# A change to a kernel

A Trainium2 kernel in raw Bass. Each change is traced through the code before it is run; then its result is given, and at the end why.

## The inputs

From the reference program:

~~~python
kernel_name = 'mk_gnn_preln_d4_gnn_r32_31c725'
~~~

The reference program's inputs, by name, type and shape:

~~~text
x: float32 [3125, 64]
src: int32 [100000]
dst: int32 [100000]
edge_attr_4: float32 [100000, 4]
edge_type_8: int32 [100000]
edge_weight1: float32 [100000, 1]
L0_gnn_W: float32 [64, 64]
L0_gnn_a: float32 [128]
L1_gnn_WM: float32 [4, 128, 64]
L1_gnn_bM: float32 [4, 64]
L1_gnn_WU: float32 [4, 1216, 64]
L1_gnn_bU: float32 [4, 64]
L1_gnn_gamma_t: float32 [4, 64]
L1_gnn_beta_t: float32 [4, 64]
L1_gnn_Wmix: float32 [4, 64, 64]
L1_gnn_bmix: float32 [4, 64]
L1_gnn_gamma_o: float32 [4, 64]
L1_gnn_beta_o: float32 [4, 64]
L2_gnn_W1: float32 [8, 64, 64]
L2_gnn_Q1: float32 [8, 64, 4]
L2_gnn_K1: float32 [8, 64, 4]
L2_gnn_b1: float32 [64]
L2_gnn_W2: float32 [8, 64, 64]
L2_gnn_Q2: float32 [8, 64, 4]
L2_gnn_K2: float32 [8, 64, 4]
L2_gnn_b2: float32 [64]
L3_gnn_weight: float32 [8, 64, 64]
L3_gnn_h_bias: float32 [64]
L3_gnn_loop_weight: float32 [64, 64]
~~~

## The kernel

This version passes the check below. Parts that the changes do not touch are left out, as marked.

~~~python
import concourse.bass as bass
from concourse import mybir
from contextlib import ExitStack
f32, i32, bf16 = mybir.dt.float32, mybir.dt.int32, mybir.dt.bfloat16
ALU, ACT, AX = mybir.AluOpType, mybir.ActivationFunctionType, mybir.AxisListType
P = 128
N = 3125
T = 25
NP = P * T
E = 100000
C = 784
BIGB, SMALLB = 28, 14
EP = P * C
F = 64
REL = 8
LAYERS = 4
FULL = N // T
BIG = 1.0e30
G = 4
GROUPS = [range(k, min(k + G, T)) for k in range(0, T, G)]
FIFTH = T // 5
PICK = 3
OWN = SMALLB - PICK
GPICK = 7
RING = 5
NO_EDGE = 1 << 20
ROUND = 12582912.0
class Steps:
    def __init__(self, eng, sem):
        self.eng, self.sem, self.n = eng, sem, 0
    def add(self, ins):
        ins.then_inc(self.sem, 1)
        self.n += 1
        return self.n
    def wait(self, n=None):
        self.eng.wait_ge(self.sem, self.n if n is None else n)
    def do(self, ins):
        self.add(ins)
        self.wait()
    def reset(self):
        if self.n:
            self.wait()
            self.eng.sem_clear(self.sem)
            self.n = 0
class Attention:
    def __init__(self, heads, rels):
        self.H, self.R = heads, rels
        self.D = F // heads
        self.D1 = self.D + 1
        self.A = heads * self.D1
        self.W = self.A + heads
        self.GW = F + heads
        self.QW = rels * heads
GAT, RGAT = Attention(1, 1), Attention(4, REL)
PNA_W = 4 * F
PNA_M = 3 * F
def pairs(b):
    return C // (2 * b)
def gnn(nc, t):
    ctx = ExitStack()
    with ctx:
        def sb(name, shape, dt=f32):
            return ctx.enter_context(nc.sbuf_tensor(name, shape, dt))
        def sem(name):
            return ctx.enter_context(nc.semaphore(name))
        def dram(name, shape, dt=f32):
            return nc.dram_tensor(name, shape, dt).ap()
# ... lines 68 to 77 left out
        X = sb("X", [P, T, F])
        Hn = sb("Hn", [P, T, F])
        Bn = sb("Bn", [P, T, F])
        Y = sb("Y", [P, T, F])
        Z = sb("Z", [P, T, F])
        gath = sb("gath", [P, 2, BIGB, F + 4])
        Bd = gath[:, :, :, :].rearrange("p h j w -> p (h j w)")[:, 0:T * F].rearrange("p (t f) -> p t f", t=T)
# ... lines 85 to 100 left out
        onehot = sb("onehot", [P, BIGB, REL])
# ... lines 102 to 107 left out
        QN = sb("QN", [P, T, 32])
        tab = sb("tab", [P, 2, REL * (F + 4)])
        XT = sb("XT", [P, 2, 512])
        ident = sb("ident", [P, P])
# ... lines 112 to 125 left out
        rden = sb("rden", [P, T])
# ... lines 127 to 148 left out
        fc = sb("fc", [P, F])
        wrel = [sb(f"wrel{k}", [F, REL * F + F]) for k in range(3)]
        wgat = sb("wgat", [F, F + 2])
        agat = sb("agat", [F, 2])
        wk = sb("wk", [F, 2, REL, 8])
        wT = sb("wT", [F, F])
        wm = sb("wm", [F, LAYERS, 2, F])
        bm = sb("bm", [P, LAYERS * F])
        wm_now = sb("wm_now", [F, 2, F])
        bm_now = sb("bm_now", [P, F])
        wu0 = sb("wu0", [F, F])
        wu = sb("wu", [P, 3, 3, F])
        wmix = sb("wmix", [F, F])
        par = sb("par", [P, 6, F])
        brow = sb("brow", [P, 3, F])
        dsti = nodes[:, 0:C].bitcast(i32)
        prevd = nodes[:, C:2 * C].bitcast(i32)
        dstf = nodes[:, 2 * C:3 * C]
        prevf = nodes[:, 3 * C:4 * C]
        qf = nodes[:, 4 * C:5 * C]
        tf = nodes[:, 5 * C:6 * C]
        HQ, HT = BIGB * P, BIGB * T
# ... lines 171 to 179 left out
        ZN = C * RGAT.QW // 7
# ... lines 181 to 183 left out
        def run_rows(w, b):
            return rows[:, 0:2 * b * w].rearrange("p (h j w) -> p h j w", h=2, j=b)
        def node_rows(w):
            return nodes[:, 0:T * w].rearrange("p (t w) -> p t w", t=T)
        def messages(w, b):
            return msgs[:, 0:2 * b * w].rearrange("p (h j w) -> p h j w", h=2, j=b)
        def dst_scores(qw):
            return qx[:, 0:2 * BIGB * qw].rearrange("p (h j w) -> p h j w", h=2, j=BIGB)
        spare = gath[:, :, :, :].rearrange("p h j w -> p (h j w)")
        PAIR = 2 * PICK * P
        near_src = spare[:, T * F:T * F + PAIR].bitcast(i32)
        near = spare[:, T * F + PAIR:T * F + PAIR + PAIR // 2].bitcast(bf16)
        tab_flat = tab[:, :, :].rearrange("p k w -> p (k w)")
        ring = [(qx if k < 3 else tab_flat)[:, k % 3 * PAIR // 2:(k % 3 + 1) * PAIR // 2].bitcast(bf16)
                for k in range(RING)]
# ... lines 199 to 205 left out
        GEDGES = GPICK * P
# ... lines 207 to 213 left out
        psT = [ctx.enter_context(nc.psum_tensor(f"psT{k}", [P, 512], f32)) for k in range(2)]
        psO = [ctx.enter_context(nc.psum_tensor(f"psO{k}", [P, 512], f32)) for k in range(2)]
        psS = [ctx.enter_context(nc.psum_tensor(f"psS{k}", [P, 512], f32)) for k in range(2)]
        psR = ctx.enter_context(nc.psum_tensor("psR", [P, 512], f32))
        psH = ctx.enter_context(nc.psum_tensor("psH", [P, 512], f32))
        picked = psH[:, 0:2 * PICK * F].rearrange("p (h x) -> p h x", h=2)
        x_in = sem("x_in")
        loads_in = sem("loads_in")
        weights_in = sem("weights_in")
# ... lines 223 to 225 left out
        xt_ready = sem("xt_ready")
        product_done = sem("product_done")
        evacuated = sem("evacuated")
# ... lines 229 to 272 left out
        nodes_in = {k: [sem(f"{k}_nodes_in{g}") for g in range(5 if k == "pna" else 1)] for k in names}
# ... lines 274 to 281 left out
        def meet(eng, who):
            eng.sem_inc(arrived, 1)
            eng.wait_ge(go[who], 1)
            eng.sem_clear(go[who])
        def meet_sp(sp):
            sp.wait_ge(arrived, 4)
            sp.sem_clear(arrived)
            for s in stage_sems:
                sp.sem_clear(s)
            for s in go.values():
                sp.sem_inc(s, 1)
        def cols(b, h, n):
            return bass.ds((b * 2 + h) * n, n)
        def bc(ap, shape):
            return ap.to_broadcast(shape)
        block = ctx.enter_context(nc.Block())
        @block.sync
        def _(sp):
            def load(dst, src, signal=loads_in):
                sp.dma_start(dst, src).then_inc(signal, 16)
# ... lines 302 to 322 left out
            def store_node_tables(table, w, bank_q=None, qw=0):
                tv = table.rearrange("(p t r) w -> p t (r w)", p=P, t=T)
                for s in range(T):
                    sp.wait_ge(evacuated, s + 1)
                    sp.dma_start(tv[:, s, :], tab[:, s % 2, 0:REL * w]).then_inc(tab_stored[s % 2], 16)
                if bank_q is not None:
                    sp.dma_start(bank_q.rearrange("(p t) w -> p t w", p=P), QN[:, :, 0:qw]).then_inc(table_stored, 16)
# ... lines 330 to 344 left out
            sp.dma_start(gat_table.rearrange("(p t) w -> p t w", p=P), gat_rows).then_inc(table_stored, 16)
            sp.dma_start(gat_q.rearrange("(p t) w -> p (t w)", p=P), s4[:, :]).then_inc(table_stored, 16)
            zr = rgat_spread.rearrange("(p c) w -> p (c w)", p=P)
            for k in range(0, C * 32, ZN):
                sp.dma_start(zr[:, k:k + ZN], zeros).then_inc(zero_filled, 16)
            for l in range(LAYERS):
                load(wm[:, l], t["L1_gnn_WM"][l].rearrange("(k f) n -> f k n", k=2), weights_in)
            load(bm[:, :], t["L1_gnn_bM"].rearrange("l f -> (l f)").partition_broadcast(P), weights_in)
            for k in range(2):
                n = str(k + 1)
                load(wrel[k][:, 0:REL * F].rearrange("f (r n) -> f r n", r=REL),
                     t["L2_gnn_W" + n].rearrange("r f n -> f r n"), weights_in)
                load(wk[:, k, :, 0:4], t["L2_gnn_K" + n].rearrange("r f n -> f r n"), weights_in)
# ... lines 358 to 368 left out
            with sp.Fori(0, LAYERS) as layer:
                one = bass.ds(layer, 1)
                wuv = t["L1_gnn_WU"][one, :, :].rearrange("l r n -> (l r) n")
                load(wu0[:, :], wuv[0:F, :])
                for g in range(3):
                    load(wu[:, :, g, :], wuv[F + g * 6 * F:F + (g + 1) * 6 * F, :].rearrange("(k p) n -> p k n", p=P))
                load(wmix[:, :], t["L1_gnn_Wmix"][one, :, :].rearrange("l f n -> (l f) n"))
                for k, nm in enumerate(("bU", "gamma_t", "beta_t", "bmix", "gamma_o", "beta_o")):
                    load(par[:, k, :], t["L1_gnn_" + nm][one, :].rearrange("l f -> (l f)").partition_broadcast(P))
                sp.wait_ge(table_ready, 1)
                sp.dma_start(pna_table.rearrange("(p t) w -> p t w", p=P), Y[:, :, :]).then_inc(table_stored, 16)
                edge_pass(PNA_W, SMALLB)
                meet_sp(sp)
# ... lines 382 to 391 left out
        def _(pool):
            steps = Steps(pool, pool_steps)
            def fetch(dst, table, idx, signal, bound):
                pool.indirect_dma_start(dst, None, table, bass.IndirectOffsetOnAxis(ap=idx, axis=0),
                                        bounds_check=bound, oob_is_err=False).then_inc(signal, 16)
            def put(table, src, idx, signal, bound):
                pool.indirect_dma_start(table, bass.IndirectOffsetOnAxis(ap=idx, axis=0), src, None,
                                        bounds_check=bound, oob_is_err=False).then_inc(signal, 16)
            def block_rows(table, idx, rows_of, landed, bound, n, own, b, h):
                nc.gpsimd.tensor_copy(idx_now[:, h, 0:own], idx[:, bass.ds((b * 2 + h) * n, own)]).then_inc(idx_ready, 1)
                pool.wait_ge(idx_ready, b * 2 + h + 1)
                pool.sem_inc(gathering, 1)
                for j in range(own):
                    fetch(rows_of(h, j), table, idx_now[:, h, j:j + 1], landed[h], bound)
            def first_pair(*a):
                for h in range(2):
                    block_rows(*a, 0, h)
            def other_pairs(*a):
                with pool.Fori(1, pairs(a[-2])) as b:
                    for h in range(2):
                        pool.wait_ge(rows_free, b * 2 + h - 1)
                        pool.sem_inc(gathering, 1)
                        block_rows(*a, b, h)
            def fix_and_nodes(w, n, key):
                for h in range(2):
                    pool.wait_ge(runs_stored[h], 16 * pairs(n))
                fetch(fixed[:, 0:w], runs[w], fix_i[:, 0:1], fix_in[key], EP - 1)
                pool.wait_ge(fixed_ready, 1)
                put(runs[w], fixed[:, 0:w], fix_i[:, 0:1], fix_out[key], EP - 1)
                return node_rows(w)
            def fetch_nodes(w, key):
                ns = node_rows(w)
                sems = nodes_in[key]
                for s in range(T):
                    fetch(ns[:, s, :], runs[w], end_i[:, s:s + 1], sems[s * len(sems) // T], EP)
# ... lines 427 to 489 left out
        def _(pe):
            def transposes(src, k, slots):
                if k >= 2:
                    pe.wait_ge(xt_ready, k - 1)
                for i, s in enumerate(slots):
                    last = nc.tensor.transpose(psT[k % 2][0:F, i * P:(i + 1) * P], src[:, s, :], ident[:, :])
                last.then_inc(transposed, 1)
            def group_products(src, rhs, n, k0):
                for g in range(len(GROUPS) + 1):
                    if g < len(GROUPS):
                        transposes(src, k0 + g, GROUPS[g])
                    if g >= 1:
                        k = k0 + g - 1
                        pe.wait_ge(xt_ready, k + 1)
                        if k >= 2:
                            pe.wait_ge(evacuated, k - 1)
                        for i, s in enumerate(GROUPS[g - 1]):
                            last = nc.tensor.matmul(psO[k % 2][:, i * n:(i + 1) * n], XT[0:F, k % 2, i * P:(i + 1) * P],
                                                    rhs, start=True, stop=True)
                        last.then_inc(product_done, 1)
            def relation_products(w):
                pe.wait_ge(operands_ready, 1)
                transposes(Hn, 0, GROUPS[0])
                for g, slots in enumerate(GROUPS):
                    if g + 1 < len(GROUPS):
                        transposes(Hn, g + 1, GROUPS[g + 1])
                    pe.wait_ge(xt_ready, g + 1)
                    for i, s in enumerate(slots):
                        if s >= 2:
                            pe.wait_ge(evacuated, s - 1)
                        lhs = XT[0:F, g % 2, i * P:(i + 1) * P]
                        nc.tensor.matmul(psO[s % 2][:, 0:REL * F], lhs, w[:, 0:REL * F], start=True, stop=True)
                        nc.tensor.matmul(psS[s % 2][:, 0:F], lhs, w[:, REL * F:], start=True, stop=True).then_inc(
                            product_done, 1)
            def pick_rows(units, n, w, hots, of, none):
                pe.wait_ge(parts_ready, 1)
                with pe.Fori(0, units) as b:
                    pe.wait_ge(picked_free, b + 1)
                    nc.tensor.matmul(psH[:, 0:n * w], none[:, 0:P], none, start=True, stop=False)
                    for s in range(T):
                        pe.wait_ge(onehot_ready, b * T + s + 1)
                        for c in range(n):
                            for part in of:
                                last = nc.tensor.matmul(psH[:, c * w:(c + 1) * w], hots[s % RING][:, c * P:(c + 1) * P],
                                                        part[:, s, :], start=False, stop=False)
                        last.then_inc(onehot_used, 1)
                    nc.tensor.matmul(psH[:, 0:n * w], none[:, 0:P], none, start=False, stop=True).then_inc(picked_done, 1)
            def total(k):
                pe.wait_ge(sum_ready, k)
                nc.tensor.matmul(psR[:, 0:F], realp[:, :], fa[:, :], start=True, stop=True).then_inc(sum_done, 1)
            def carry_attention(a, k):
                last = run_rows(a.W, BIGB)[:, 1, BIGB - 1, 0:a.A]
                pe.wait_ge(sum_ready, k + 1)
                nc.tensor.transpose(psT[0][0:a.A, 0:P], before_c[:, 0:a.A], ident[:, :])
                nc.tensor.transpose(psT[0][0:a.A, P:2 * P], last, ident[:, :]).then_inc(sum_done, 1)
                pe.wait_ge(sum_ready, k + 2)
                nc.tensor.transpose(psO[0][:, 0:a.A], cD[0:a.A, 0:P], ident[0:a.A, 0:a.A])
                nc.tensor.transpose(psO[0][:, P:P + a.A], cA[0:a.A, 0:P], ident[0:a.A, 0:a.A]).then_inc(sum_done, 1)
# ... lines 548 to 556 left out
            with pe.Fori(0, pairs(BIGB)) as b:
                for h in range(2):
                    pe.wait_ge(oh_ready, b * 2 + h + 1)
                    for j in range(BIGB):
                        last = nc.tensor.matmul(psH[:, 0:T], oh_q[:, h, :, j], oh_t[:, h, :, j], start=False, stop=False)
                    last.then_inc(oh_used, 1)
            nc.tensor.matmul(psH[:, 0:T], zl, zr, start=False, stop=True).then_inc(sum_done, 1)
            pe.wait_ge(sum_ready, 2)
            nc.tensor.matmul(psS[0][:, 0:1], upper[:, :], col1[:, :], start=True, stop=True).then_inc(sum_done, 1)
            pe.wait_ge(sum_ready, 3)
            nc.tensor.matmul(psS[1][:, 0:P], cB[:, :], ident[:, :], start=True, stop=True).then_inc(sum_done, 1)
            for k in range(2):
                pe.wait_ge(sum_ready, 4 + 2 * k)
                for r in range(REL):
                    last = nc.tensor.transpose(psR[0:F, r * F:(r + 1) * F], wrel[k][:, r * F:(r + 1) * F], ident[0:F, 0:F])
                last.then_inc(sum_done, 1)
                pe.wait_ge(sum_ready, 5 + 2 * k)
                for r in range(REL):
                    last = nc.tensor.matmul(psS[0][0:F, 8 * r:8 * (r + 1)], wT8[:, r * F:(r + 1) * F], wk[:, k, r, :],
                                            start=True, stop=True)
                last.then_inc(sum_done, 1)
            pick_rows(pairs(BIGB) * 2, GPICK, GAT.GW, ring_g, parts_g, nothing_g)
            carry_attention(GAT, 7)
            meet(pe, "pe")
            NG = len(GROUPS)
            with pe.Fori(0, LAYERS) as layer:
                pe.wait_ge(operands_ready, 1)
                group_products(Hn, wm_now[:, :, :].rearrange("f k n -> f (k n)"), 2 * F, 0)
                pick_rows(pairs(SMALLB), 2 * PICK, F, ring, parts, nothing)
                pe.wait_ge(sum_ready, 1)
                last = run_rows(PNA_W, SMALLB)[:, 1, SMALLB - 1, :]
                nc.tensor.transpose(psT[0][:, 0:P], last[:, 0:P], ident[:, :])
                nc.tensor.transpose(psT[1][:, 0:P], last[:, P:2 * P], ident[:, :]).then_inc(sum_done, 1)
                pe.wait_ge(sum_ready, 2)
                nc.tensor.transpose(psO[0][:, 0:P], cA[:, 0:P], ident[:, :])
                nc.tensor.transpose(psO[0][:, P:2 * P], cD[:, 0:P], ident[:, :]).then_inc(sum_done, 1)
                for s in range(T + 1):
                    if s < T:
                        k = NG + s
                        if s % FIFTH == 0:
                            pe.wait_ge(act_done, s // FIFTH + 1)
                        pe.wait_ge(xt_ready, k - 1)
                        for i in range(3):
                            nc.tensor.transpose(psT[k % 2][:, i * P:(i + 1) * P], feats[:, s, i * P:(i + 1) * P], ident[:, :])
                        nc.tensor.transpose(psT[k % 2][0:F, 3 * P:4 * P], Hn[:, s, :], ident[:, :]).then_inc(transposed, 1)
                    if s >= 1:
                        k = NG + s - 1
                        pe.wait_ge(xt_ready, k + 1)
                        pe.wait_ge(evacuated, k - 1)
                        for i in range(3):
                            nc.tensor.matmul(psO[k % 2][:, 0:3 * F], XT[:, k % 2, i * P:(i + 1) * P],
                                             wu[:, i, :, :].rearrange("p g n -> p (g n)"), start=(i == 0), stop=False)
                        nc.tensor.matmul(psO[k % 2][:, 0:F], XT[0:F, k % 2, 3 * P:4 * P], wu0[:, :], start=False,
                                         stop=True).then_inc(product_done, 1)
                total(3)
                total(4)
                pe.wait_ge(operands_ready, 2)
                group_products(Y, wmix[:, :], F, NG + T)
                total(5)
                total(6)
                meet(pe, "pe")
            for k in range(2):
                relation_products(wrel[k])
                carry_attention(RGAT, 0)
                meet(pe, "pe")
            relation_products(wrel[2])
            pe.wait_ge(sum_ready, 1)
            nc.tensor.transpose(psT[0][0:F, 0:P], run_rows(F, SMALLB)[:, 1, SMALLB - 1, :], ident[:, :]).then_inc(sum_done, 1)
            pe.wait_ge(sum_ready, 2)
            nc.tensor.transpose(psO[0][:, 0:F], cD[0:F, 0:P], ident[0:F, 0:F]).then_inc(sum_done, 1)
        @block.scalar
        def _(act):
            asked = [0]
            def func(out, in_, fn, **kw):
                asked[0] += 1
                act.wait_ge(act_asked, asked[0])
                nc.scalar.activation(out, in_, fn, **kw).then_inc(act_done, 1)
            def end():
                asked[0] = 0
                meet(act, "act")
            def group_copies(k0, per_slot=False):
                for g, slots in enumerate(GROUPS):
                    k, n = k0 + g, len(slots) * P
                    act.wait_ge(transposed, k + 1)
                    if k >= 2:
                        act.wait_ge(product_done, G * (g - 1) if per_slot else k - 1)
                    nc.scalar.copy(XT[0:F, k % 2, 0:n], psT[k % 2][0:F, 0:n]).then_inc(xt_ready, 1)
            def layer_norm():
                func(s1[:, :], s2[:, :], ACT.Sqrt)
            def load_near(u, src, table):
                act.dma_start(src, t[table][bass.ds(u, 1), :].rearrange("b e -> (b e)").partition_broadcast(P)).then_inc(
                    near_in, 16)
            def next_near(u, out, src, table):
                act.wait_ge(near_in, u * 16 + 16)
                nc.scalar.activation(out, src, ACT.Identity, bias=first_node[:, 0:1]).then_inc(near_ready, 1)
                act.wait_ge(near_ready, u + 1)
                act.sem_inc(gathering, 1)
                load_near(u + 1, src, table)
            def edge_attention(a, picks=False):
                mv = messages(a.A, BIGB)
                near_of = (near_g, near_src_g, "gat_near")
# ... lines 658 to 686 left out
            edge_attention(GAT, True)
            func(Z[:, :, :], Z[:, :, :], ACT.Exp)
            layer_norm()
            end()
            NG = len(GROUPS)
            with act.Fori(0, LAYERS) as layer:
                group_copies(0)
                mv = messages(PNA_M, SMALLB)
                def messages_of(rows_, b, h, some):
                    nc.scalar.activation(mv[:, h, some, 0:F], rows_, ACT.Copy, scale=-1.0).then_inc(msgs_ready, 1)
                    nc.scalar.activation(mv[:, h, some, F:2 * F], rows_, ACT.Copy).then_inc(msgs_ready, 1)
                    nc.scalar.activation(mv[:, h, some, 2 * F:], rows_, ACT.Square).then_inc(msgs_ready, 1)
                def gathered_messages(b, h):
                    act.wait_ge(msgs_free, b * 2 + h + 1)
                    act.sem_inc(gathering, 1)
                    now = slice(h * SMALLB, (h + 1) * SMALLB)
                    nc.scalar.activation(cont_now[:, now], cont[:, cols(b, h, SMALLB)], ACT.Copy).then_inc(msgs_ready, 1)
                    nc.scalar.activation(negs_now[:, now], start[:, cols(b, h, SMALLB)], ACT.Copy,
                                         scale=-BIG).then_inc(msgs_ready, 1)
                    act.wait_ge(rows_in["pna"][h], (layer * pairs(SMALLB) + b + 1) * 16 * OWN)
                    messages_of(landing[h], b, h, slice(0, OWN))
                    act.wait_ge(msgs_ready, (b * 2 + h) * 8 + 5 + 3 * h)
                    act.sem_inc(rows_free, 1)
                def picked_messages(b, h):
                    messages_of(picked[:, h].rearrange("p (j f) -> p j f", j=PICK), b, h, slice(OWN, SMALLB))
                def pair_messages(b, more):
                    gathered_messages(b, 0)
                    if more:
                        act.wait_ge(onehot_ready, b * T + T)
                        next_near(b + 1, *near_of)
                    act.wait_ge(picked_done, b + 1)
                    picked_messages(b, 0)
                    act.wait_ge(msgs_free, b * 2 + 2)
                    picked_messages(b, 1)
                    act.wait_ge(msgs_ready, b * 16 + 11)
                    act.sem_inc(picked_free, 1)
                    gathered_messages(b, 1)
# ... lines 724 to 730 left out
                pair_messages(last, False)
                act.wait_ge(near_in, 16 * (last + 2))
                for s in range(T + 1):
                    if s < T:
# ... lines 735 to 738 left out
                        act.wait_ge(transposed, k + 1)
                        act.wait_ge(product_done, k - 1)
                        nc.scalar.copy(XT[:, k % 2, 0:3 * P], psT[k % 2][:, 0:3 * P])
                        nc.scalar.copy(XT[0:F, k % 2, 3 * P:], psT[k % 2][0:F, 3 * P:]).then_inc(xt_ready, 1)
                    if s >= 1:
                        act.wait_ge(product_done, NG + s)
                        nc.scalar.copy(Y[:, s - 1, :], psO[(NG + s - 1) % 2][:, 0:F]).then_inc(base_ready, 1)
                func(fb[:, :], fc[:, :], ACT.Sqrt)
                group_copies(NG + T)
                func(fb[:, :], fc[:, :], ACT.Sqrt)
                end()
            for k in range(2):
                if k == 0:
                    layer_norm()
                group_copies(0, per_slot=True)
# ... lines 754 to 759 left out
        def _(dve):
            st = Steps(dve, dve_steps)
            V = nc.vector
            asked, sums = [0], [0]
            def tt(out, a, b, op):
                st.do(V.tensor_tensor(out, a, b, op))
            def ts(out, a, x, op, y=None, op1=None):
                if y is None:
                    st.do(V.tensor_scalar(out, a, x, None, op))
                else:
                    st.do(V.tensor_scalar(out, a, x, y, op, op1))
            def copy(out, a):
                st.do(V.tensor_copy(out, a))
            def ask(wait=True):
                asked[0] += 1
                dve.sem_inc(act_asked, 1)
                if wait:
                    dve.wait_ge(act_done, asked[0])
            def ask_pe(wait=True):
                sums[0] += 1
                dve.sem_inc(sum_ready, 1)
                if wait:
                    dve.wait_ge(sum_done, sums[0])
            def end():
                st.reset()
                asked[0] = sums[0] = 0
                meet(dve, "dve")
            def over_t(x, w=F):
                return bc(x.unsqueeze(2), [P, x.shape[1], w])
            def over_f(x):
                return bc(x.unsqueeze(1), [P, T, F])
            def layer_norm():
                st.do(V.tensor_reduce(s3[:, :], X[:, :, :], AX.X, ALU.add))
                ts(s3[:, :], s3[:, :], 1.0 / F, ALU.mult)
                tt(Hn[:, :, :], X[:, :, :], over_t(s3[:, :]), ALU.subtract)
                tt(Z[:, :, :], Hn[:, :, :], Hn[:, :, :], ALU.mult)
                st.do(V.tensor_reduce(s2[:, :], Z[:, :, :], AX.X, ALU.add))
                ts(s2[:, :], s2[:, :], 1.0 / F, ALU.mult, 1e-5, ALU.add)
                ask()
                st.do(V.reciprocal(s3[:, :], s1[:, :]))
                tt(Hn[:, :, :], Hn[:, :, :], over_t(s3[:, :]), ALU.mult)
                ts(Hn[:, :, :], Hn[:, :, :], 0.0, ALU.max)
            def batch_norm(buf, gamma, beta):
                def sum_of(of):
                    st.do(V.tensor_reduce(fa[:, :], of.rearrange("p t f -> p f t"), AX.X, ALU.add))
                    ask_pe()
                sum_of(buf)
                ts(fb[:, :], psR[:, 0:F], 1.0 / N, ALU.mult)
                tt(buf, buf, over_f(fb[:, :]), ALU.subtract)
                tt(Z[:, :, :], buf, buf, ALU.mult)
                sum_of(Z[:, :, :])
                ts(fc[:, :], psR[:, 0:F], 1.0 / N, ALU.mult, 1e-5, ALU.add)
                ask()
                st.do(V.reciprocal(fb[:, :], fb[:, :]))
                tt(fb[:, :], fb[:, :], gamma, ALU.mult)
                tt(buf, buf, over_f(fb[:, :]), ALU.mult)
                tt(buf, buf, over_f(beta), ALU.add)
            def block_masks(b, h, n, extra=None):
                st.add(V.tensor_copy(cont_now[:, 0:n], cont[:, cols(b, h, n)]))
                st.add(V.tensor_scalar(negs_now[:, 0:n], start[:, cols(b, h, n)], -BIG, None, ALU.mult))
                if extra is not None:
                    st.add(V.tensor_copy(extra_now[:, 0:n], extra[:, cols(b, h, n)]))
                st.wait()
            def finish_block(h):
                st.wait()
                dve.sem_inc(block_done[h], 1)
                st.reset()
            def one_hot(hots, of, u, s):
                dve.wait_ge(onehot_used, u * T + s + 1)
                V.tensor_scalar(hots[s % RING], of, float(s), None, ALU.is_equal).then_inc(onehot_ready, 1)
            def split(of, table, rest):
                copy(of[0], table)
                tt(rest, table, of[0], ALU.subtract)
                copy(of[1], rest)
                tt(rest, rest, of[1], ALU.subtract)
                copy(of[2], rest)
            def scan(out, data0, data1, initial, op0, op1):
                return V.tensor_tensor_scan(out, data0, data1, initial, op0, op1)
            def evacuate(k0, n, take):
                for g, slots in enumerate(GROUPS):
                    k = k0 + g
                    dve.wait_ge(product_done, k + 1)
                    take(slice(slots[0], slots[-1] + 1), psO[k % 2][:, 0:len(slots) * n].rearrange(
                        "p (s n) -> p s n", n=n))
                    st.wait()
                    dve.sem_inc(evacuated, 1)
            def edge_attention(a, key, picks=0):
# ... lines 847 to 856 left out
                st.reset()
                def attend(b, h, hots=False):
                    u = b * 2 + h + 1
                    block_masks(b, h, n, etyf if a.R > 1 else None)
# ... lines 861 to 976 left out
            def take_gat(sl, ps):
                st.add(V.tensor_copy(gat_rows[:, sl, :], ps[:, :, 0:GAT.GW]))
                st.add(V.tensor_copy(s4[:, sl], ps[:, :, GAT.GW]))
# ... lines 980 to 994 left out
            def floor_of(x, step):
                ts(x, x, 0.5, ALU.add, 1.0 / step, ALU.mult)
                ts(x, x, -0.5, ALU.add)
                ts(x, x, ROUND, ALU.add)
                ts(x, x, -ROUND, ALU.add)
# ... lines 1000 to 1065 left out
            ts(first_node[:, :], first_node[:, :], -float(T), ALU.mult)
            st.do(V.memset(nothing_g, 0.0))
            split(parts_g, gat_rows, nodes[:, 6 * C:6 * C + T * GAT.GW].rearrange("p (t w) -> p t w", t=T))
            dve.sem_inc(parts_ready, 1)
            dve.sem_inc(onehot_used, RING)
            dve.sem_inc(msgs_free, 2)
            dve.wait_ge(weights_in, 16 * (5 + 8 + 3))
            sums[0] = 5
            for k in range(2):
                ask_pe()
                copy(wT8, psR[0:F, :])
                ask_pe()
                small = psS[0][0:F, 0:8 * REL].rearrange("f (r w) -> f r w", r=REL)
# ... lines 1079 to 1088 left out
            tt(X[:, :, :], X[:, :, :], Y[:, :, :], ALU.add)
            layer_norm()
            end()
            NG = len(GROUPS)
            with dve.Fori(0, LAYERS) as layer:
                st.add(V.tensor_copy(bm_now[:, :], bm[:, bass.ds(layer * F, F)]))
                copy(wm_now[:, :, :], wm[:, bass.ds(layer, 1), :, :].rearrange("f l k n -> f (l k) n"))
                dve.sem_inc(operands_ready, 1)
                def take_pna(sl, ps):
                    n = sl.stop - sl.start
                    st.add(V.tensor_copy(Y[:, sl, :], ps[:, :, 0:F]))
                    tt(Bn[:, sl, :], ps[:, :, F:2 * F], bc(bm_now[:, :].unsqueeze(1), [P, n, F]), ALU.add)
                evacuate(0, 2 * F, take_pna)
# ... lines 1102 to 1117 left out
                def block_pair(b, one_hots):
# ... lines 1119 to 1121 left out
                    for h in range(2):
# ... lines 1123 to 1125 left out
                        for j in range(n):
# ... lines 1127 to 1131 left out
                            if j:
                                st.wait(st.n - 1)
                            st.add(V.scalar_tensor_tensor(rv[:, h, j, 2 * F:], before[:, 2 * F:],
                                                          cont_now[:, h * n + j:h * n + j + 1], mv[:, h, j, F:], ALU.mult, ALU.add))
# ... lines 1136 to 1147 left out
                st.do(scan(cD[:, 1:], contT[:, :], psT[1][:, 0:P], 0.0, ALU.mult, ALU.add))
                ask_pe()
                dve.wait_ge(fix_in["pna"], layer * 16 + 16)
                st.add(V.tensor_tensor(fixed[:, 0:2 * F], psO[0][:, 0:P], fixed[:, 0:2 * F], ALU.max))
                tt(fixed[:, 2 * F:], psO[0][:, P:2 * P], fixed[:, 2 * F:], ALU.add)
                dve.sem_inc(fixed_ready, 1)
                dve.wait_ge(loads_in, 16 * 11)
                ts(par[:, 0, :], par[:, 0, :], 1.0 / float(N) ** 0.5, ALU.mult)
                def aggregates(g):
                    sl = slice(g * FIFTH, (g + 1) * FIFTH)
                    nmax, amax, asum, asq = (node_rows(PNA_W)[:, sl, k * F:(k + 1) * F] for k in range(4))
                    mean, mx, mn, _, var, s_ = (feats[:, sl, k * F:(k + 1) * F] for k in range(6))
                    dve.wait_ge(nodes_in["pna"][g], (layer + 1) * 16 * FIFTH)
                    st.add(V.tensor_tensor(Z[:, sl, :], asum, over_t(rden[:, sl]), ALU.mult))
                    st.add(V.tensor_tensor(var, asq, over_t(rden[:, sl]), ALU.mult))
                    tt(s_, asum, Bd[:, sl, :], ALU.add)
                    tt(Z[:, sl, :], Z[:, sl, :], Z[:, sl, :], ALU.mult)
                    st.add(V.tensor_tensor(mx, amax, Bn[:, sl, :], ALU.add))
                    tt(var, var, Z[:, sl, :], ALU.subtract)
                    st.add(V.tensor_tensor(mn, Bn[:, sl, :], nmax, ALU.subtract))
                    st.add(V.tensor_scalar(var, var, 0.0, None, ALU.max))
                    tt(mean, s_, over_t(rden[:, sl]), ALU.mult)
                    ask(False)
                aggregates(0)
                for g in range(5):
                    if g < 4:
                        aggregates(g + 1)
                    for s in range(g * FIFTH, (g + 1) * FIFTH):
                        ps = psO[(NG + s) % 2]
                        dve.wait_ge(base_ready, s + 1)
                        st.do(V.scalar_tensor_tensor(Y[:, s, :], ps[:, F:2 * F], amp[:, s:s + 1], Y[:, s, :],
                                                     ALU.mult, ALU.add))
                        st.do(V.scalar_tensor_tensor(Y[:, s, :], ps[:, 2 * F:3 * F], att[:, s:s + 1], Y[:, s, :],
                                                     ALU.mult, ALU.add))
                        dve.sem_inc(evacuated, 1)
                st.do(V.scalar_tensor_tensor(Y[:, :, :], Y[:, :, :], 1.0 / float(N) ** 0.5, over_f(par[:, 0, :]),
                                             ALU.mult, ALU.add))
                batch_norm(Y[:, :, :], par[:, 1, :], par[:, 2, :])
                dve.sem_inc(operands_ready, 1)
                def take_mix(sl, ps):
                    st.add(V.tensor_tensor(Bn[:, sl, :], ps, bc(par[:, 3, :].unsqueeze(1), [P, sl.stop - sl.start, F]),
                                           ALU.add))
                evacuate(NG + T, F, take_mix)
                st.do(V.scalar_tensor_tensor(Bn[:, :, :], Bn[:, :, :], 0.01, Bn[:, :, :], ALU.mult, ALU.max))
                tt(Y[:, :, :], Bn[:, :, :], Hn[:, :, :], ALU.add)
                batch_norm(Y[:, :, :], par[:, 4, :], par[:, 5, :])
                st.do(V.scalar_tensor_tensor(Hn[:, :, :], Y[:, :, :], 0.0, Hn[:, :, :], ALU.max, ALU.add))
                end()
            def evacuate_relations(w, take):
                for s in range(T):
                    tv = tab[:, s % 2, 0:REL * w].rearrange("p (r w) -> p r w", r=REL)
                    dve.wait_ge(product_done, s + 1)
                    if s >= 2:
                        dve.wait_ge(tab_stored[s % 2], 16 * (s // 2))
                    take(s, tv, psO[s % 2][:, :].rearrange("p (r w) -> p r w", r=REL), psS[s % 2])
                    st.wait()
                    dve.sem_inc(evacuated, 1)
            def take_rgat(s, tv, ps, small):
                st.add(V.tensor_copy(tv[:, :, 0:F], ps))
                st.add(V.tensor_copy(tv[:, :, F:], small[:, 0:32].rearrange("p (r w) -> p r w", r=REL)))
                st.add(V.tensor_copy(QN[:, s, :], small[:, 32:64]))
# ... lines 1209 to 1222 left out
            def take_rgcn(s, tv, ps, small):
                st.add(V.tensor_tensor(tv, ps, bc(brow[:, 2, :].unsqueeze(1), [P, REL, F]), ALU.add))
                st.add(V.tensor_copy(Bn[:, s, :], small[:, 0:F]))
# ... lines 1226 to 1254 left out
_WEIGHTS = ("L0_gnn_W", "L0_gnn_a", "L1_gnn_WM", "L1_gnn_bM", "L1_gnn_WU", "L1_gnn_bU", "L1_gnn_gamma_t",
# ... lines 1256 to 1258 left out
def kernel(**inputs):
# ... lines 1260 to 1263 left out
    def padded(a, n, fill=0):
        a = np.asarray(a)
        return np.concatenate([a, np.full((n - a.shape[0],) + a.shape[1:], fill, a.dtype)])
    def near_sources(n, pick):
        a = arrays["src"].reshape(P, C // n, n)[:, :, n - pick:]
        return padded(np.ascontiguousarray(a.transpose(1, 2, 0)).reshape(2 * pairs(BIGB), -1), 2 * pairs(BIGB) + 2)
# ... lines 1270 to 1281 left out
    t = {k: nc.dram_tensor(f"in_{k}", a.shape, mb.dt.from_np(a.dtype), kind="ExternalInput").ap()
         for k, a in arrays.items()}
    t["out"] = nc.dram_tensor("out_x", (NP, F), mb.dt.float32, kind="ExternalOutput").ap()
# ... lines 1285 to 1288 left out
~~~

## The check

Each version is built for the chip and then run in the instruction-level simulator with its race detector on. The run must end, and the outputs must be finite and agree with the reference within bounds. A version can fail by a data race, a semaphore race, a deadlock, NaN or inf, wrong values, a read of memory that it has not written, or a refusal by the build. The simulator fills memory that was never written with NaN and refuses most reads of bytes that still belong to an earlier tile.

## Change 1, to the kernel above

~~~diff
--- before.py
+++ after.py
@@ -18,6 +18,7 @@
 BIG = 1.0e30
 G = 4
 GROUPS = [range(k, min(k + G, T)) for k in range(0, T, G)]
+BIG_GROUPS = [range(k, min(k + 2 * G, T)) for k in range(0, T, 2 * G)]
 FIFTH = T // 5
 PICK = 3
 OWN = SMALLB - PICK
@@ -152,13 +153,12 @@
         agat = sb("agat", [F, 2])
         wk = sb("wk", [F, 2, REL, 8])
         wT = sb("wT", [F, F])
-        wm = sb("wm", [F, LAYERS, 2, F])
+        wm = sb("wm", [P, LAYERS, 2, F])
         bm = sb("bm", [P, LAYERS * F])
-        wm_now = sb("wm_now", [F, 2, F])
         bm_now = sb("bm_now", [P, F])
         wu0 = sb("wu0", [F, F])
         wu = sb("wu", [P, 3, 3, F])
-        wmix = sb("wmix", [F, F])
+        wmix = sb("wmix", [P, F])
         par = sb("par", [P, 6, F])
         brow = sb("brow", [P, 3, F])
         dsti = nodes[:, 0:C].bitcast(i32)
@@ -189,6 +189,8 @@
             return msgs[:, 0:2 * b * w].rearrange("p (h j w) -> p h j w", h=2, j=b)
         def dst_scores(qw):
             return qx[:, 0:2 * BIGB * qw].rearrange("p (h j w) -> p h j w", h=2, j=BIGB)
+        wm_two = tab[:, :, :].rearrange("p k w -> p (k w)")[:, 2 * PICK * P:2 * PICK * P + 4 * F]
+        wmix_two = onehot[:, :, :].rearrange("p j r -> p (j r)")[:, 0:2 * F]
         spare = gath[:, :, :, :].rearrange("p h j w -> p (h j w)")
         PAIR = 2 * PICK * P
         near_src = spare[:, T * F:T * F + PAIR].bitcast(i32)
@@ -348,7 +350,8 @@
             for k in range(0, C * 32, ZN):
                 sp.dma_start(zr[:, k:k + ZN], zeros).then_inc(zero_filled, 16)
             for l in range(LAYERS):
-                load(wm[:, l], t["L1_gnn_WM"][l].rearrange("(k f) n -> f k n", k=2), weights_in)
+                for h in range(2):
+                    load(wm[h * F:(h + 1) * F, l], t["L1_gnn_WM"][l].rearrange("(k f) n -> f k n", k=2), weights_in)
             load(bm[:, :], t["L1_gnn_bM"].rearrange("l f -> (l f)").partition_broadcast(P), weights_in)
             for k in range(2):
                 n = str(k + 1)
@@ -372,7 +375,8 @@
                 load(wu0[:, :], wuv[0:F, :])
                 for g in range(3):
                     load(wu[:, :, g, :], wuv[F + g * 6 * F:F + (g + 1) * 6 * F, :].rearrange("(k p) n -> p k n", p=P))
-                load(wmix[:, :], t["L1_gnn_Wmix"][one, :, :].rearrange("l f n -> (l f) n"))
+                for h in range(2):
+                    load(wmix[h * F:(h + 1) * F, :], t["L1_gnn_Wmix"][one, :, :].rearrange("l f n -> (l f) n"))
                 for k, nm in enumerate(("bU", "gamma_t", "beta_t", "bmix", "gamma_o", "beta_o")):
                     load(par[:, k, :], t["L1_gnn_" + nm][one, :].rearrange("l f -> (l f)").partition_broadcast(P))
                 sp.wait_ge(table_ready, 1)
@@ -507,6 +511,28 @@
                             last = nc.tensor.matmul(psO[k % 2][:, i * n:(i + 1) * n], XT[0:F, k % 2, i * P:(i + 1) * P],
                                                     rhs, start=True, stop=True)
                         last.then_inc(product_done, 1)
+            def pair_products(src, two, n, k0, groups):
+                for g in range(len(groups) + 1):
+                    if g < len(groups):
+                        k = k0 + g
+                        if k >= 2:
+                            pe.wait_ge(xt_ready, k - 1)
+                        for i, s in enumerate(groups[g][::2]):
+                            w = min(2, T - s) * F
+                            last = nc.tensor.transpose(psT[k % 2][0:w, i * P:(i + 1) * P],
+                                                       src[:, s:s + w // F, :].rearrange("p t f -> p (t f)"), ident[:, :])
+                        last.then_inc(transposed, 1)
+                    if g >= 1:
+                        k = k0 + g - 1
+                        pe.wait_ge(xt_ready, k + 1)
+                        if k >= 2:
+                            pe.wait_ge(evacuated, k - 1)
+                        for i, s in enumerate(groups[g - 1][::2]):
+                            w = min(2, T - s)
+                            last = nc.tensor.matmul(psO[k % 2][:, 2 * i * n:(2 * i + w) * n],
+                                                    XT[0:w * F, k % 2, i * P:(i + 1) * P], two[0:w * F, 0:w * n],
+                                                    start=True, stop=True)
+                        last.then_inc(product_done, 1)
             def relation_products(w):
                 pe.wait_ge(operands_ready, 1)
                 transposes(Hn, 0, GROUPS[0])
@@ -581,7 +607,7 @@
             NG = len(GROUPS)
             with pe.Fori(0, LAYERS) as layer:
                 pe.wait_ge(operands_ready, 1)
-                group_products(Hn, wm_now[:, :, :].rearrange("f k n -> f (k n)"), 2 * F, 0)
+                pair_products(Hn, wm_two, 2 * F, 0, GROUPS)
                 pick_rows(pairs(SMALLB), 2 * PICK, F, ring, parts, nothing)
                 pe.wait_ge(sum_ready, 1)
                 last = run_rows(PNA_W, SMALLB)[:, 1, SMALLB - 1, :]
@@ -611,7 +637,7 @@
                 total(3)
                 total(4)
                 pe.wait_ge(operands_ready, 2)
-                group_products(Y, wmix[:, :], F, NG + T)
+                pair_products(Y, wmix_two, F, NG + T, BIG_GROUPS)
                 total(5)
                 total(6)
                 meet(pe, "pe")
@@ -641,6 +667,17 @@
                     if k >= 2:
                         act.wait_ge(product_done, G * (g - 1) if per_slot else k - 1)
                     nc.scalar.copy(XT[0:F, k % 2, 0:n], psT[k % 2][0:F, 0:n]).then_inc(xt_ready, 1)
+            def pair_copies(k0, groups):
+                for g, slots in enumerate(groups):
+                    k, n = k0 + g, len(slots) // 2 * P
+                    act.wait_ge(transposed, k + 1)
+                    if k >= 2:
+                        act.wait_ge(product_done, k - 1)
+                    if len(slots) % 2:
+                        last = nc.scalar.copy(XT[0:F, k % 2, n:n + P], psT[k % 2][0:F, n:n + P])
+                    if n:
+                        last = nc.scalar.copy(XT[:, k % 2, 0:n], psT[k % 2][:, 0:n])
+                    last.then_inc(xt_ready, 1)
             def layer_norm():
                 func(s1[:, :], s2[:, :], ACT.Sqrt)
             def load_near(u, src, table):
@@ -690,7 +727,7 @@
             end()
             NG = len(GROUPS)
             with act.Fori(0, LAYERS) as layer:
-                group_copies(0)
+                pair_copies(0, GROUPS)
                 mv = messages(PNA_M, SMALLB)
                 def messages_of(rows_, b, h, some):
                     nc.scalar.activation(mv[:, h, some, 0:F], rows_, ACT.Copy, scale=-1.0).then_inc(msgs_ready, 1)
@@ -744,7 +781,7 @@
                         act.wait_ge(product_done, NG + s)
                         nc.scalar.copy(Y[:, s - 1, :], psO[(NG + s - 1) % 2][:, 0:F]).then_inc(base_ready, 1)
                 func(fb[:, :], fc[:, :], ACT.Sqrt)
-                group_copies(NG + T)
+                pair_copies(NG + T, BIG_GROUPS)
                 func(fb[:, :], fc[:, :], ACT.Sqrt)
                 end()
             for k in range(2):
@@ -799,15 +836,15 @@
                 st.do(V.reciprocal(s3[:, :], s1[:, :]))
                 tt(Hn[:, :, :], Hn[:, :, :], over_t(s3[:, :]), ALU.mult)
                 ts(Hn[:, :, :], Hn[:, :, :], 0.0, ALU.max)
-            def batch_norm(buf, gamma, beta):
+            def batch_norm(buf, squares, gamma, beta):
                 def sum_of(of):
                     st.do(V.tensor_reduce(fa[:, :], of.rearrange("p t f -> p f t"), AX.X, ALU.add))
                     ask_pe()
                 sum_of(buf)
                 ts(fb[:, :], psR[:, 0:F], 1.0 / N, ALU.mult)
                 tt(buf, buf, over_f(fb[:, :]), ALU.subtract)
-                tt(Z[:, :, :], buf, buf, ALU.mult)
-                sum_of(Z[:, :, :])
+                tt(squares, buf, buf, ALU.mult)
+                sum_of(squares)
                 ts(fc[:, :], psR[:, 0:F], 1.0 / N, ALU.mult, 1e-5, ALU.add)
                 ask()
                 st.do(V.reciprocal(fb[:, :], fb[:, :]))
@@ -835,8 +872,8 @@
                 copy(of[2], rest)
             def scan(out, data0, data1, initial, op0, op1):
                 return V.tensor_tensor_scan(out, data0, data1, initial, op0, op1)
-            def evacuate(k0, n, take):
-                for g, slots in enumerate(GROUPS):
+            def evacuate(k0, n, take, groups=GROUPS):
+                for g, slots in enumerate(groups):
                     k = k0 + g
                     dve.wait_ge(product_done, k + 1)
                     take(slice(slots[0], slots[-1] + 1), psO[k % 2][:, 0:len(slots) * n].rearrange(
@@ -1069,7 +1106,7 @@
             dve.sem_inc(parts_ready, 1)
             dve.sem_inc(onehot_used, RING)
             dve.sem_inc(msgs_free, 2)
-            dve.wait_ge(weights_in, 16 * (5 + 8 + 3))
+            dve.wait_ge(weights_in, 16 * (2 * LAYERS + 1 + 8 + 3))
             sums[0] = 5
             for k in range(2):
                 ask_pe()
@@ -1092,7 +1129,11 @@
             NG = len(GROUPS)
             with dve.Fori(0, LAYERS) as layer:
                 st.add(V.tensor_copy(bm_now[:, :], bm[:, bass.ds(layer * F, F)]))
-                copy(wm_now[:, :, :], wm[:, bass.ds(layer, 1), :, :].rearrange("f l k n -> f (l k) n"))
+                st.do(V.memset(wm_two, 0.0))
+                for h in range(2):
+                    half = slice(h * F, (h + 1) * F)
+                    copy(wm_two[half, 2 * F * h:2 * F * (h + 1)].rearrange("f (k n) -> f k n", k=2),
+                         wm[half, bass.ds(layer, 1), :, :].rearrange("f l k n -> f (l k) n"))
                 dve.sem_inc(operands_ready, 1)
                 def take_pna(sl, ps):
                     n = sl.stop - sl.start
@@ -1151,27 +1192,36 @@
                 st.add(V.tensor_tensor(fixed[:, 0:2 * F], psO[0][:, 0:P], fixed[:, 0:2 * F], ALU.max))
                 tt(fixed[:, 2 * F:], psO[0][:, P:2 * P], fixed[:, 2 * F:], ALU.add)
                 dve.sem_inc(fixed_ready, 1)
-                dve.wait_ge(loads_in, 16 * 11)
+                dve.wait_ge(loads_in, 16 * 12)
                 ts(par[:, 0, :], par[:, 0, :], 1.0 / float(N) ** 0.5, ALU.mult)
-                def aggregates(g):
+                st.do(V.memset(wmix_two, 0.0))
+                for h in range(2):
+                    half = slice(h * F, (h + 1) * F)
+                    copy(wmix_two[half, half], wmix[half, :])
+                def aggregates(g, part):
                     sl = slice(g * FIFTH, (g + 1) * FIFTH)
                     nmax, amax, asum, asq = (node_rows(PNA_W)[:, sl, k * F:(k + 1) * F] for k in range(4))
                     mean, mx, mn, _, var, s_ = (feats[:, sl, k * F:(k + 1) * F] for k in range(6))
-                    dve.wait_ge(nodes_in["pna"][g], (layer + 1) * 16 * FIFTH)
-                    st.add(V.tensor_tensor(Z[:, sl, :], asum, over_t(rden[:, sl]), ALU.mult))
-                    st.add(V.tensor_tensor(var, asq, over_t(rden[:, sl]), ALU.mult))
-                    tt(s_, asum, Bd[:, sl, :], ALU.add)
-                    tt(Z[:, sl, :], Z[:, sl, :], Z[:, sl, :], ALU.mult)
-                    st.add(V.tensor_tensor(mx, amax, Bn[:, sl, :], ALU.add))
-                    tt(var, var, Z[:, sl, :], ALU.subtract)
-                    st.add(V.tensor_tensor(mn, Bn[:, sl, :], nmax, ALU.subtract))
-                    st.add(V.tensor_scalar(var, var, 0.0, None, ALU.max))
-                    tt(mean, s_, over_t(rden[:, sl]), ALU.mult)
-                    ask(False)
-                aggregates(0)
+                    if part == 0:
+                        dve.wait_ge(nodes_in["pna"][g], (layer + 1) * 16 * FIFTH)
+                        st.add(V.tensor_tensor(Z[:, sl, :], asum, over_t(rden[:, sl]), ALU.mult))
+                        st.add(V.tensor_tensor(var, asq, over_t(rden[:, sl]), ALU.mult))
+                    elif part == 1:
+                        st.wait()
+                        tt(Z[:, sl, :], Z[:, sl, :], Z[:, sl, :], ALU.mult)
+                        st.add(V.tensor_tensor(s_, asum, Bd[:, sl, :], ALU.add))
+                    elif part == 2:
+                        st.add(V.tensor_tensor(var, var, Z[:, sl, :], ALU.subtract))
+                        st.add(V.tensor_tensor(mx, amax, Bn[:, sl, :], ALU.add))
+                    else:
+                        st.wait()
+                        st.add(V.tensor_scalar(var, var, 0.0, None, ALU.max))
+                        st.add(V.tensor_tensor(mn, Bn[:, sl, :], nmax, ALU.subtract))
+                        tt(mean, s_, over_t(rden[:, sl]), ALU.mult)
+                        ask(False)
+                for part in range(4):
+                    aggregates(0, part)
                 for g in range(5):
-                    if g < 4:
-                        aggregates(g + 1)
                     for s in range(g * FIFTH, (g + 1) * FIFTH):
                         ps = psO[(NG + s) % 2]
                         dve.wait_ge(base_ready, s + 1)
@@ -1180,18 +1230,21 @@
                         st.do(V.scalar_tensor_tensor(Y[:, s, :], ps[:, 2 * F:3 * F], att[:, s:s + 1], Y[:, s, :],
                                                      ALU.mult, ALU.add))
                         dve.sem_inc(evacuated, 1)
-                st.do(V.scalar_tensor_tensor(Y[:, :, :], Y[:, :, :], 1.0 / float(N) ** 0.5, over_f(par[:, 0, :]),
-                                             ALU.mult, ALU.add))
-                batch_norm(Y[:, :, :], par[:, 1, :], par[:, 2, :])
+                        if g < 4 and s % FIFTH < 4:
+                            aggregates(g + 1, s % FIFTH)
+                    sl = slice(g * FIFTH, (g + 1) * FIFTH)
+                    st.add(V.scalar_tensor_tensor(Y[:, sl, :], Y[:, sl, :], 1.0 / float(N) ** 0.5,
+                                                  bc(par[:, 0, :].unsqueeze(1), [P, FIFTH, F]), ALU.mult, ALU.add))
+                st.wait()
+                batch_norm(Y[:, :, :], Z[:, :, :], par[:, 1, :], par[:, 2, :])
                 dve.sem_inc(operands_ready, 1)
                 def take_mix(sl, ps):
-                    st.add(V.tensor_tensor(Bn[:, sl, :], ps, bc(par[:, 3, :].unsqueeze(1), [P, sl.stop - sl.start, F]),
-                                           ALU.add))
-                evacuate(NG + T, F, take_mix)
-                st.do(V.scalar_tensor_tensor(Bn[:, :, :], Bn[:, :, :], 0.01, Bn[:, :, :], ALU.mult, ALU.max))
-                tt(Y[:, :, :], Bn[:, :, :], Hn[:, :, :], ALU.add)
-                batch_norm(Y[:, :, :], par[:, 4, :], par[:, 5, :])
-                st.do(V.scalar_tensor_tensor(Hn[:, :, :], Y[:, :, :], 0.0, Hn[:, :, :], ALU.max, ALU.add))
+                    tt(Bn[:, sl, :], ps, bc(par[:, 3, :].unsqueeze(1), [P, sl.stop - sl.start, F]), ALU.add)
+                    st.do(V.scalar_tensor_tensor(Bn[:, sl, :], Bn[:, sl, :], 0.01, Bn[:, sl, :], ALU.mult, ALU.max))
+                    st.add(V.tensor_tensor(Z[:, sl, :], Bn[:, sl, :], Hn[:, sl, :], ALU.add))
+                evacuate(NG + T, F, take_mix, BIG_GROUPS)
+                batch_norm(Z[:, :, :], Y[:, :, :], par[:, 4, :], par[:, 5, :])
+                st.do(V.scalar_tensor_tensor(Hn[:, :, :], Z[:, :, :], 0.0, Hn[:, :, :], ALU.max, ALU.add))
                 end()
             def evacuate_relations(w, take):
                 for s in range(T):
~~~

### Trace

1. Hunks in order.
- `BIG_GROUPS`: slots 0-7, 8-15, 16-23, 24.
- `wm` and `wmix` grow to P partitions; `wm_now` is removed.
- `wm_two` = `tab` flat columns 768..1024; `wmix_two` = `onehot` flat columns 0..128.
- SP: `wm` loaded twice per layer on `weights_in`; `wmix` twice on `loads_in`.
- PE: `pair_products` (psT, psO, XT; `xt_ready`, `transposed`, `evacuated`, `product_done`), called for GROUPS and BIG_GROUPS.
- ACT: `pair_copies`, called twice.
- DVE: `batch_norm` takes `squares`; `evacuate` takes `groups`; the `weights_in` wait is recounted.
- DVE: memset and fill of `wm_two`; `loads_in` wait 16*12; memset and fill of `wmix_two`.
- DVE: `aggregates` cut into four parts placed between slots; Y scaled per fifth; `take_mix` writes Z; Y and Z swap in the second norm.

2. Aliases. PAIR = 2*3*128 = 768. `tab_flat` has 2*8*68 = 1088 columns. `ring[3]` is columns 0..384 and `ring[4]` is 384..768, so `wm_two` at 768..1024 overlaps neither and fits. `onehot` has 28*8 = 224 columns, and 128 fit. `ring_g` and the other uses of `onehot` are in lines left out; the `meet` before each layer separates the stages.

3. First writes. Both views are memset whole by `st.do`, then filled by `copy`, which waits. `wm_two` is done before the first `operands_ready` increment, `wmix_two` before the second; PE waits for 1 and 2. In the next layer the memsets come after `meet`; PE's last matmuls were already awaited by DVE through `product_done` and `sum_done`. The copies for h=1 start at partition 64 on both input and output, one SBUF input each.

4. DMA counts. `weights_in`: old 5 = 4 `wm` + `bm`; new 8 + 1, matching `2 * LAYERS + 1`. `loads_in`: 1 + 3 + 2 + 6 = 12, the full count. The `wmix` read follows that wait. Any other waiter on `weights_in` would sit in lines left out.

5. `pair_products` with GROUPS, n=128. g=0, k=0: slots 0 and 2, w=128, transposes into psT[0] columns 0..256; input [128, 2*64] contiguous. Matmuls write psO[0][:, 0:256] and [256:512], contraction 128. Rows 0..63 of XT are slot s and meet columns 0..128 of the block diagonal; rows 64..127 meet columns 128..256. The output is slot-major with stride n, as `evacuate` reads it. g=6: slot 24, w=64, psT[0][0:64, 0:128]; `pair_copies` has n=0 and takes the odd branch, XT[0:64, 0, 0:128]; matmul uses `two[0:64, 0:128]`. All reads are written first. Each semaphore gains 7 = NG, so the slot loop's numbering stands.

6. BIG_GROUPS, n=64, k=32..35. k=32: four transposes fill 512 columns of psT[0]; outputs of 128 columns at 0, 128, 256, 384. Waits: `xt_ready` >= 31, then 33; ACT waits `product_done` >= 31; `evacuated` >= 31. After the slot loop all stand at 32. k=35: slot 24, psO[1][:, 0:64], `evacuated` >= 34 comes from k=33. Does `evacuate` free the bank early? It runs `st.wait()` before the increment. No cycle appears.

7. Deadlock in the interleaving? PE at s=5 waits `act_done` >= 2. In the same trip the matmul of slot 4 comes after that wait. DVE issues `ask(False)` for fifth 1 in part 3, after slot 3. Slot 3's matmul is in PE trip s=4, before the wait. ACT's request for fifth 1 is in lines 735-738, left out; taken at s=5 it follows the copy of Y slot 3 in trip s=4, so `base_ready` reaches 4 and DVE gets to the ask. Slot 4 then follows. At s=20 the ask for fifth 4 comes after slot 18, the same pattern. The chain completes.

8. DVE ordering inside `aggregates`. The Trainium skill, "VectorE: DVE Perf Modes", warns that a same-engine read-after-write needs a semaphore. For g=0 the four parts run back to back with nothing between.
- Part 0 adds steps a (Z) and b (`var`).
- Part 1: `st.wait()` covers a and b; `tt` squares Z and waits; `st.add` writes `s_` (step d), not awaited.
- Part 2: `var - Z` reads b and the square, both awaited; `mx` reads `amax` and Bn, written earlier and awaited. Neither touches `s_`.
- Part 3: `st.wait()` covers d and part 2; `var` max, `mn`, then `tt(mean, s_, ...)` waits for the whole count before `ask`.
Do `s_` (columns 320..384) and `var` (256..320) overlap? They are disjoint slices of `feats`. For g>=1 the `st.do` pairs add further waits. Does `Steps.wait` count right? `n` grows with each add, and the semaphore counts each completion, so the full count means all are done.

9. Per-fifth scaling of Y. After slot 4, `st.add` rewrites Y[:, 0:5]. Those slots were written by ACT (awaited on `base_ready`) and by two `st.do`. ACT meanwhile writes Y slot 5 onward, disjoint bytes. `par[:, 0]` was scaled by `ts` earlier. The `st.wait()` after the loop precedes `batch_norm`. The value equals the old whole-tensor form.

10. PSUM in the slot loop. ACT reads psO[k%2][:, 0:F], then DVE reads the same bank after `base_ready`. The increment of `evacuated` still follows both `st.do`, and the aggregates parts touch no PSUM. PE's wait `evacuated` >= k-1 guards the bank.

11. Second half values. `take_mix`: `tt` writes Bn, `st.do` applies the leaky step, `st.add` writes Z = Bn + Hn, awaited by `evacuate`. Z's earlier role as squares ended with the awaited reduce. Then `batch_norm(Z, Y, ...)` overwrites Y with squares. Is PE still reading Y? Its last transpose of Y (k=35) precedes ACT's copy, the matmul and `product_done` >= 36, which DVE awaited in `evacuate`; the old code wrote Y at this point under the same chain. Hn = max(Z, 0) + Hn matches. Y at layer end now holds squares; the next layer's `take_pna` rewrites all 25 slots, and reads after the loop are partly left out.

12. Tiling legality. The slot-24 matmul contracts over 64 rows from partition 0, alone in its group, so no two row tiles share a bank. Transposes are fp32 into at most 128 partitions. Outputs are at most 256 columns within one bank, each with start and stop set, nothing accumulating. Space per partition: `wm` and `wmix` keep their row size, and 512 bytes of `wm_now` go.

13. Weighing. No fault shows in the printed lines: counts, banks, first writes and same-engine waits all close. The riskiest new accesses are the memset of `wm_two` over `tab` and of `wmix_two` over `onehot`; the first is closed by `ring` ending at column 768 and by `dve.sem_inc(operands_ready, 1)` after the awaited copies. The deciding lines for other users of those bytes (attend, edge_attention) are left out. The version is expected to pass.

Verdict before the run: it passes the check (chance of passing: 77 in 100).

### Result

The version passed the check.

## Why change 1 passed

A near version deadlocked:

~~~text
DeadlockException: Deadlock detected!
simulate(): machine quiescent with 8 timeline(s) still parked — deadlock:
  Core 0: ACT waits for DVE, DVE waits for ACT.
  The program has branches, so an instruction said to be still to come may never run.
  Core 0: ACT is stuck at I-5408 (Activation, kernel.py:659): act_asked (Sem133) is 1 and must be >= 2. DVE I-7371 (EventSemaphore, just before kernel.py:1229) adds 1 on each pass of its loop, and DVE is stuck in that loop at I-7409; 14 more instructions would add to it.
[cut]
~~~

From that version to this one:

~~~diff
--- before.py
+++ after.py
@@ -1214,12 +1214,11 @@
                         st.add(V.tensor_tensor(var, var, Z[:, sl, :], ALU.subtract))
                         st.add(V.tensor_tensor(mx, amax, Bn[:, sl, :], ALU.add))
-                    elif part == 3:
+                    else:
                         st.wait()
                         st.add(V.tensor_scalar(var, var, 0.0, None, ALU.max))
                         st.add(V.tensor_tensor(mn, Bn[:, sl, :], nmax, ALU.subtract))
-                    else:
                         tt(mean, s_, over_t(rden[:, sl]), ALU.mult)
                         ask(False)
-                for part in range(5):
+                for part in range(4):
                     aggregates(0, part)
                 for g in range(5):
@@ -1232,5 +1231,5 @@
                                                      ALU.mult, ALU.add))
                         dve.sem_inc(evacuated, 1)
-                        if g < 4:
+                        if g < 4 and s % FIFTH < 4:
                             aggregates(g + 1, s % FIFTH)
                     sl = slice(g * FIFTH, (g + 1) * FIFTH)
~~~

The weakest place is the request for the next fifth. In the slot loop DVE waits on `dve.wait_ge(base_ready, s + 1)`. ACT raises `base_ready` for a slot only in its next trip, with the copy into `Y[:, s - 1, :]`, after `product_done`. PE's trip s=5 opens with `pe.wait_ge(act_done, s // FIFTH + 1)`, value 2, and issues slot 4's matmul only after it. So slot 4 cannot reach DVE until fifth 1 has been asked for. The rule comes from the code: the ask for fifth g+1 must be issued before DVE waits on the last slot of fifth g.

`if g < 4 and s % FIFTH < 4` with four parts keeps this: part 3 holds `ask(False)` and runs after slot 3, whose matmul lies in PE trip s=4.

The near version had five parts, with `ask(False)` in part 4, run only after slot 4. The message fits: ACT is stuck at I-5408 with `act_asked` at 1, needing 2, while DVE is stuck at I-7409, likely the wait for `base_ready` to reach 5. Such a cycle of semaphore waits would hang a chip as well (not run).

The trace in hindsight. The forecast was right. Step 7 decided it: it placed the ask after slot 3, ahead of PE's wait for `act_done` at 2, the cycle that the near version closed.

Step 7 guessed that ACT's request sits at s=5, in left-out lines; the near message shows ACT waiting for `act_asked` at 2, which fits the guess but does not name the trip. Steps 2, 4, 11 and 13 rested on left-out lines: other users of `tab` and `onehot`, other waiters on `weights_in`, reads of Y after the loop. The pass settles those for the simulator's run, not for the chip.

To carry over. When a semaphore request is moved in between the trips of a pipelined loop, list what each later wait of the asking engine depends on, and check that the request is issued before the first wait whose producer sits behind the answer to that request.
